# A change to a kernel

A Trainium2 kernel in raw Bass. Each change is traced through the code before it is run; then its result is given, and at the end why.

## The inputs

From the reference program:

~~~python
kernel_name = 'mk_adaln_d1_jaxref_r4_0c9ad8'
~~~

The reference program's inputs, by name, type and shape:

~~~text
L0_attn_X_embed: float32 [2, 4096, 256]
L0_attn_Wq: float32 [256, 256]
L0_attn_bq: float32 [256]
L0_attn_Wk: float32 [256, 256]
L0_attn_bk: float32 [256]
L0_attn_Wv: float32 [256, 256]
L0_attn_bv: float32 [256]
L0_attn_Wo: float32 [256, 256]
L0_attn_bo: float32 [256]
L0_ffn_Wg: float32 [256, 8]
L0_ffn_bg: float32 [8]
L0_ffn_W1: float32 [8, 256, 512]
L0_ffn_b1: float32 [8, 512]
L0_ffn_W2: float32 [8, 512, 256]
L0_ffn_b2: float32 [8, 256]
L0_ffn_gamma: float32 [256]
L0_ffn_beta: float32 [256]
L0_c: float32 [2, 256]
L0_wmod: float32 [256, 1536]
~~~

## The kernel

This version passes the check below. Parts that the changes do not touch are left out, as marked.

~~~python
from contextlib import ExitStack
import concourse.bass as bass
from concourse import mybir
F32 = mybir.dt.float32
BF16 = mybir.dt.bfloat16
ALU = mybir.AluOpType
ACT = mybir.ActivationFunctionType
AX = mybir.AxisListType
P = 128
ROWS = 256
D = 256
DH = 16
GROUPS = D // DH
POS = ROWS * GROUPS
CHUNK = 1024
NCHUNK = POS // CHUNK
TILES = POS // P
NE = 8
FF = 512
NF = FF // P
NB = 2
BLOCKS = NB * 4096 // ROWS
EPS = 1e-5
SLOTS = NCHUNK * TILES
HEAD = ((0, 2), (2, 3), (5, 3))
BODY_FIRST = 8
BODY_ITERS = 4
BATCHES = len(HEAD) + 2 * BODY_ITERS
HI, MID, LO = range(3)
TERMS = ((HI, HI), (HI, MID), (MID, HI), (HI, LO), (LO, HI), (MID, MID), (MID, LO), (LO, MID))
PRE_PIECES = ("h1T", "Q", "K", "V")
HEAD_PIECES = ("h1T", "Wo", "Q", "K", "h2T", "logits", "V", "gT", "b2")
POST_PIECES = tuple(k for k in HEAD_PIECES if k not in PRE_PIECES)
EXPERT_PIECES = ("F01", "F23", "Y")
PER_BLOCK = len(HEAD_PIECES) + NE * len(EXPERT_PIECES)
GATE_LINKS = 8
CONST_LOADS = 19
def piece_no(i, kind, e=0):
    fixed = isinstance(i, int)
    if fixed and i < 1:
        return len(PRE_PIECES) * (i + 1) + PRE_PIECES.index(kind)
    base = 2 * len(PRE_PIECES) + PER_BLOCK * (i - 1)
    kinds = HEAD_PIECES
    if fixed and i >= BLOCKS - 1:
        kinds = POST_PIECES
        base = base - (len(PRE_PIECES) if i >= BLOCKS else 0)
    if kind in EXPERT_PIECES:
        return base + len(kinds) + len(EXPERT_PIECES) * e + EXPERT_PIECES.index(kind)
    return base + kinds.index(kind)
def adaln_layer(nc, x, Wq, bq, Wk, bk, Wv, bv, Wo, bo, Wg, bg, W1, b1, W2, b2, gamma, beta, c, wmod, out):
    with ExitStack() as ctx:
        def sb(name, shape, dt=F32):
            return ctx.enter_context(nc.sbuf_tensor(name, shape, dt))
        def ps(name, shape):
            return ctx.enter_context(nc.psum_tensor(name, shape, F32))
        def sem(name):
            return ctx.enter_context(nc.semaphore(name))
        E = [[sb(f"E{s}{j}", [P, POS]) for j in range(3)] for s in range(2)]
        qT = [sb(f"qT{s}", [P, POS], BF16) for s in range(2)]
        kT = [sb(f"kT{s}", [P, POS], BF16) for s in range(2)]
        wsum = [sb(f"wsum{s}", [P, 3, NCHUNK, 2, 32]) for s in range(2)]
        xin = sb("xin", [P, 2, D])
        h1T = sb("h1T", [P, 2, ROWS])
        qf = sb("qf", [P, 2, ROWS])
        kf = sb("kf", [P, 2, ROWS])
        qparts = sb("qparts", [P, 3, 2, ROWS], BF16)
        kparts = sb("kparts", [P, 3, 2, ROWS], BF16)
        vT = [sb(f"vT{s}", [P, 2, ROWS]) for s in range(2)]
        x1 = [sb(f"x1{s}", [P, 2, D]) for s in range(2)]
        ao = sb("ao", [P, 2, D])
        h2 = sb("h2", [P, 2, D])
        h2T = sb("h2T", [P, 2, ROWS])
        y = sb("y", [P, 2, D])
        w1s = sb("w1s", [P, 2, FF])
        w2s = sb("w2s", [P, NF, D])
        hid = sb("hid", [P, NF, ROWS])
# ... lines 77 to 82 left out
        sa_r, c1a_r, ga_r, sb_r, c1b_r, gscale_r = (sb(f"{n}_r", [P, NB, D]) for n in mod_names)
# ... lines 84 to 88 left out
        nmax = [sb(f"nmax{s}", [P, 3, NCHUNK]) for s in range(2)]
        zc = [sb(f"zc{s}", [P, 3, NCHUNK]) for s in range(2)]
        nall = [sb(f"nall{s}", [P, 3]) for s in range(2)]
        dmax = [sb(f"dmax{s}", [P, 3, NCHUNK]) for s in range(2)]
        emax = [sb(f"emax{s}", [P, 3, NCHUNK]) for s in range(2)]
        zz = [sb(f"zz{s}", [P, 3, NCHUNK]) for s in range(2)]
        zsum = [sb(f"zsum{s}", [P, 3]) for s in range(2)]
        rz = [sb(f"rz{s}", [P, 3]) for s in range(2)]
# ... lines 97 to 111 left out
        S = [ps(f"S{n}", [P, 2, 512]) for n in range(3)]
        R = ps("R", [P, 2, ROWS])
        M = ps("M", [P, 2, ROWS])
        q_dram = nc.dram_tensor("q_dram", [3, GROUPS, DH, ROWS], BF16, kind="Internal").ap()
        k_dram = nc.dram_tensor("k_dram", [3, GROUPS, DH, ROWS], BF16, kind="Internal").ap()
# ... lines 117 to 127 left out
        scr3 = E[1][1][:, 4 * D:6 * D].rearrange("p (b d) -> p b d", b=2)
        waits_passed = sem("waits_passed")
        consts_in = sem("consts_in")
        x_in, x1_in, w1_in, w2_in = sem("x_in"), sem("x1_in"), sem("w1_in"), sem("w2_in")
# ... lines 132 to 134 left out
        c_exp, c_silu, c_link = sem("c_exp"), sem("c_silu"), sem("c_link")
        mod_ready, mod_taken, mod_link, rows_ready = sem("mod_ready"), sem("mod_taken"), sem("mod_link"), sem("rows_ready")
        scores_ready, max_ready, exp_done = sem("scores_ready"), sem("max_ready"), sem("exp_done")
        nall_ready, dmax_ready, emax_ready, zz_ready = sem("nall_ready"), sem("dmax_ready"), sem("emax_ready"), sem("zz_ready")
        zsum_ready, rz_ready, wsum_ready = sem("zsum_ready"), sem("rz_ready"), sem("wsum_ready")
        r_tile_done, r_taken = sem("r_tile_done"), sem("r_taken")
        m_ready, m_taken = sem("m_ready"), sem("m_taken")
        stats = {n: (sem(f"bn_{n}"), sem(f"mean_ready_{n}"), sem(f"ve_ready_{n}"), sem(f"rstd_ready_{n}"),
                     sem(f"norm_ready_{n}")) for n in ("one", "two", "out")}
        h1_scaled, h1_ready, h2_scaled, h2_ready = sem("h1_scaled"), sem("h1_ready"), sem("h2_scaled"), sem("h2_ready")
        hi_ready, rest_ready, mid_ready, q_split, k_split = (sem(n) for n in ("hi_ready", "rest_ready", "mid_ready", "q_split", "k_split"))
        x1_biased, x1_ready, x1_shifted = sem("x1_biased"), sem("x1_ready"), sem("x1_shifted")
        gate_link, lgd_ready, lge_ready, gate_ready = sem("gate_link"), sem("lgd_ready"), sem("lge_ready"), sem("gate_ready")
        out_scaled, out_ready = sem("out_scaled"), sem("out_ready")
        def due(count):
            return not isinstance(count, int) or count > 0
        def on_its_own(eng, count):
            if not isinstance(count, int):
                eng.sem_inc(waits_passed, 1)
        class Chain:
            def __init__(self, eng, s, done):
                self.eng, self.sem, self.done = eng, s, done
            def __call__(self, ins):
                self.done = self.done + 1
                ins.then_inc(self.sem, 1)
                self.eng.wait_ge(self.sem, self.done)
                on_its_own(self.eng, self.done)
        def over_blocks(eng, block):
            block(0, 0, pre=True, att=True, post=False)
            with eng.Fori(0, (BLOCKS - 2) // 2) as pair:
                block(2 * pair + 1, 1, pre=True, att=True, post=True)
                block(2 * pair + 2, 0, pre=True, att=True, post=True)
            block(BLOCKS - 1, 1, pre=False, att=True, post=True)
            block(BLOCKS, 0, pre=False, att=False, post=True)
        def batch_index(i, b):
            return BATCHES * i + b
        def set_of(parity, b):
            return (parity + b) % 2
        def score_buffer(first, slot):
            at = NCHUNK * (first if isinstance(first, int) else BODY_FIRST) + slot
            return at % 3
        def tile_cols(tile):
            return bass.ts(tile, P)
        x_blocks = x.rearrange("b (n t p) d -> (b n) p t d", t=2, p=P)
        out_blocks = out.rearrange("b (n t p) d -> (b n) p t d", t=2, p=P)
        def rows_of_batch(rows, i):
            return rows[:, i // (BLOCKS // NB), :].unsqueeze(1).to_broadcast([P, 2, D])
        def row_of_batch(rows, i):
            return rows[:, i // (BLOCKS // NB), :]
# ... lines 184 to 187 left out
            def cload(dst, src):
                loads[0] += 1
                sp.dma_start(dst, src, allow_slow_non_contiguous=True).then_inc(consts_in, 16)
# ... lines 191 to 203 left out
            def load_expert_up(e):
                sp.dma_start(w1s[:, :, :], W1[e].rearrange("(k p) f -> p k f", p=P)).then_inc(w1_in, 16)
            def load_expert_down(e):
                sp.dma_start(w2s[:, :, :], W2[e].rearrange("(f p) n -> p f n", p=P)).then_inc(w2_in, 16)
# ... lines 208 to 232 left out
            def load_x(n):
                sp.dma_start(xin[:, :, :], x_blocks[n]).then_inc(x_in, 16)
# ... lines 235 to 243 left out
                    def refill(e_done, e_next):
                        sp.wait_ge(m_ready, piece_no(i, "F23", e_done) + 1)
                        on_its_own(sp, piece_no(i, "F23", e_done) + 1)
                        load_expert_up(e_next)
                        sp.wait_ge(m_ready, piece_no(i, "Y", e_done) + 1)
                        on_its_own(sp, piece_no(i, "Y", e_done) + 1)
                        load_expert_down(e_next)
# ... lines 251 to 265 left out
        def _(pe):
            def bank_free(i, kind):
                if due(piece_no(i, kind)):
                    pe.wait_ge(m_taken, piece_no(i, kind))
            def transposes(dst, src):
                for k in range(2):
                    for t in range(2):
                        last = pe.transpose(dst[:, k, t * P:(t + 1) * P], src[:, t, k * P:(k + 1) * P], ident[:, :])
                return last
            def project(w, src, m):
                for k in range(2):
                    last = pe.matmul(M[:, m, :], w[:, k, m * P:(m + 1) * P], src[:, k, :], start=(k == 0), stop=(k == 1))
                return last
            def by_tokens(src, w, t, cols):
                for k in range(2):
                    last = pe.matmul(M[:, t, 0:cols], src[:, k, t * P:(t + 1) * P], w[:, k, :], start=(k == 0), stop=(k == 1))
                return last
            def pre_piece(i, kind, half):
                if half == 0:
                    bank_free(i, kind)
                if kind == "h1T":
                    pe.wait_ge(h1_ready, i + 2)
                    transposes(M, xin).then_inc(m_ready, 1)
                else:
                    if half == 0:
                        pe.wait_ge(m_taken, piece_no(i, "h1T") + 1)
                    last = project({"Q": wq_s, "K": wk_s, "V": wv_s}[kind], h1T, half)
                    if half == 1:
                        last.then_inc(m_ready, 1)
            def post_piece(i, kind, half, parity):
# ... lines 296 to 313 left out
                elif kind == "b2":
                    pe.wait_ge(m_taken, piece_no(i, "gT") + 1)
                    pe.matmul(M[:, 0, :], gT[:, 0:P], b2_s[:, :], start=True, stop=True)
                    pe.matmul(M[:, 1, :], gT[:, P:2 * P], b2_s[:, :], start=True, stop=True).then_inc(m_ready, 1)
            def up_tile(i, e, f):
                kind = "F01" if f < 2 else "F23"
                if f % 2 == 0:
                    pe.wait_ge(w1_in, 16 * (NE * (i - 1) + e + 1))
                    pe.wait_ge(m_taken, piece_no(i, kind, e))
                for k in range(2):
                    last = pe.matmul(M[:, f % 2, :], w1s[:, k, f * P:(f + 1) * P], h2T[:, k, :], start=(k == 0), stop=(k == 1))
                if f % 2 == 1:
                    last.then_inc(m_ready, 1)
            def down_part(i, e, part):
                t, f = part // NF, part % NF
                if part == 0:
                    pe.wait_ge(w2_in, 16 * (NE * (i - 1) + e + 1))
                    pe.wait_ge(m_taken, piece_no(i, "Y", e))
                last = pe.matmul(M[:, t, :], hid[:, f, t * P:(t + 1) * P], w2s[:, f, :], start=(f == 0), stop=(f == NF - 1))
                if part == 2 * NF - 1:
                    last.then_inc(m_ready, 1)
            def scores(i, first, slot, parity):
                n = SLOTS * i + NCHUNK * first + slot
                at_start = isinstance(first, int) and first == 0 and slot < 2
                if due(n - 1 if at_start else n - 2):
                    pe.wait_ge(exp_done, n - 1 if at_start else n - 2)
                tile = first + slot // NCHUNK
                for h in range(2):
                    q0 = (slot % NCHUNK) * CHUNK + h * 512
                    last = pe.matmul(S[score_buffer(first, slot)][:, h, :], kT[parity][:, tile_cols(tile)],
                                     qT[parity][:, q0:q0 + 512], start=True, stop=True)
                last.then_inc(scores_ready, 1)
            def weighted(B, tiles, bset, unit, opens, closes):
                j, half, e = unit // 4, unit // 2 % 2, unit % 2
                if unit == 0:
                    pe.wait_ge(wsum_ready, B + 1)
                for q in range(4):
                    a0 = ((4 * half + q) * 2 + e) * ROWS
                    last = pe.matmul(R[32 * q:32 * q + 32, half, :], wsum[bset][:, j, 2 * half + q // 2, e, :],
                                     E[bset][j][:, a0:a0 + ROWS], start=(opens and unit == 0),
                                     stop=(closes and j == tiles - 1 and e == 1), skip_group_check=True)
                if unit % 4 == 3:
                    last.then_inc(r_tile_done, 1)
            pe.wait_ge(c_silu, 1)
            for b in range(NB):
                for n in range(3):
                    at = 3 * b + n
                    for k in range(2):
                        last = pe.matmul(S[at // 2][:, at % 2, :], cwide[:, k, b, :], wmod_s[:, k, n * 512:(n + 1) * 512],
                                         start=(k == 0), stop=(k == 1))
# ... lines 364 to 367 left out
                    pre_piece(-1, kind, half)
            pe.wait_ge(rows_ready, 1)
            PRE_AT = {(0, 7): ("h1T", 0), (1, 6): ("Q", 0), (1, 7): ("Q", 1), (1, 9): ("K", 0), (1, 10): ("K", 1),
                      (2, 2): ("V", 0), (2, 3): ("V", 1)}
            POST_AT = {(1, 3): ("Wo", 0), (1, 4): ("Wo", 1), (1, 11): ("h2T", 0), (2, 1): ("logits", 0),
                       (2, 7): ("gT", 0), (2, 9): ("b2", 0)}
            UNITS = {5: (0, 1), 6: (2, 3), 9: (4,), 10: (5, 6), 11: (7, 8, 9)}
            LATE_SLOT, LATE_UNITS = 2, (10, 11)
            HEAD_UNITS = ({4: (0, 1), 5: (2, 3), 6: (4, 5), 7: (6, 7)},
                          {5: (0, 1), 8: (2, 3), 11: (4, 5)},
                          {5: (0, 1), 6: (2, 3), 8: (4, 5), 10: (6, 7), 11: (8, 9)})
            HEAD_LATE = ({LATE_SLOT: LATE_UNITS}, {0: (8, 9), 1: (10, 11)}, {0: (6, 7)})
            UP_AT = {0: 0, 1: 1, 3: 2, 4: 3}
            DOWN_AT = {7: (0, 1, 2), 8: (3, 4, 5), 9: (6, 7)}
            def pe_block(i, parity, pre, att, post):
                if att:
                    pe.wait_ge(qk_in, 16 * 2 * len(TERMS) * (i + 1))
                for b, (first, tiles) in enumerate(HEAD):
                    B = batch_index(i, b)
                    before = HEAD[b - 1][1] if b > 0 else 3
                    before2 = HEAD[b - 2][1] if b > 1 else 3
                    for slot in range(NCHUNK * tiles):
                        if att:
                            scores(i, first, slot, parity)
                        if (b < 2 and post) or (b == 2 and att):
                            for unit in HEAD_LATE[b].get(slot, ()):
                                weighted(B - 2, before2, set_of(parity, b), unit, False, b == 1)
                        if (b == 0 and post) or (b > 0 and att):
                            if b == 1 and slot == 5 and post:
                                pe.wait_ge(r_taken, i)
                            for unit in HEAD_UNITS[b].get(slot, ()):
                                weighted(B - 1, before, set_of(parity, b - 1), unit, b == 1, False)
                        if post and (b, slot) in POST_AT:
                            post_piece(i, *POST_AT[b, slot], parity)
                        if pre and (b, slot) in PRE_AT:
                            pre_piece(i, *PRE_AT[b, slot])
                with pe.Fori(0, BODY_ITERS) as it:
                    for h in range(2):
                        b = len(HEAD) + 2 * it + h
                        B = batch_index(i, b)
                        bset = set_of(parity, len(HEAD) + h)
                        first = BODY_FIRST + 6 * it + 3 * h
                        for slot in range(NCHUNK * 3):
                            if att:
                                scores(i, first, slot, parity)
                                if slot == LATE_SLOT:
                                    for unit in LATE_UNITS:
                                        weighted(B - 2, 3, bset, unit, False, False)
                                for unit in UNITS.get(slot, ()):
                                    weighted(B - 1, 3, 1 - bset, unit, False, False)
                            if post and slot in UP_AT:
                                up_tile(i, 2 * it + h, UP_AT[slot])
                            if post:
                                for part in DOWN_AT.get(slot, ()):
                                    down_part(i, 2 * it + h, part)
            over_blocks(pe, pe_block)
        @block.scalar
        def _(act):
            def exp_chunk(i, first, slot, b, bset):
                j, ch = slot // NCHUNK, slot % NCHUNK
                if ch == 0:
                    last_use = TILES * i + first + j - (5 if isinstance(b, int) and b > 0 else 6)
                    if due(last_use + 1):
                        act.wait_ge(r_tile_done, last_use + 1)
                act.wait_ge(max_ready, SLOTS * i + NCHUNK * first + slot + 1)
                nc.scalar.activation(E[bset][j][:, ch * CHUNK:(ch + 1) * CHUNK].rearrange("p (h n) -> p h n", h=2),
                                     S[score_buffer(first, slot)][:, :, :], ACT.Exp, bias=nmax[bset][:, j, ch:ch + 1],
                                     accum_out=zc[bset][:, j, ch:ch + 1]).then_inc(exp_done, 1)
            def exp_maxima(i, b, tiles, bset):
                act.wait_ge(dmax_ready, batch_index(i, b) + 1)
                nc.scalar.activation(emax[bset][:, 0:tiles, :], dmax[bset][:, 0:tiles, :], ACT.Exp).then_inc(emax_ready, 1)
            def pre_take(i, kind, parity):
                act.wait_ge(m_ready, piece_no(i, kind) + 1)
                if kind == "h1T":
                    last = nc.scalar.activation(h1T[:, :, :], M[:, :, :], ACT.Copy)
                else:
                    if kind != "V":
                        if due(i + 1):
                            act.wait_ge(q_split if kind == "Q" else k_split, i + 1)
                    dst, bias, scale = {"Q": (qf, bq_c, 1.0 / D), "K": (kf, bk_c, 1.0), "V": (vT[parity], bv_c, 1.0)}[kind]
                    for m in range(2):
                        last = nc.scalar.activation(dst[:, m, :], M[:, m, :], ACT.Identity, bias=bias[:, m:m + 1], scale=scale)
                last.then_inc(m_taken, 1)
            def post_take(i, kind):
                if kind == "gate exp":
                    act.wait_ge(lgd_ready, i)
                    nc.scalar.activation(lge[:, :, :], lgd[:, :, :], ACT.Exp).then_inc(lge_ready, 1)
                    return
                act.wait_ge(m_ready, piece_no(i, kind) + 1)
                if kind == "h2T":
                    nc.scalar.activation(h2T[:, :, :], M[:, :, :], ACT.Copy).then_inc(m_taken, 1)
                else:
                    nc.scalar.activation(gT[:, :], M[0:NE, 0, :], ACT.Copy).then_inc(m_taken, 1)
            def hidden_take(i, kind, e):
                act.wait_ge(m_ready, piece_no(i, kind, e) + 1)
                for n in range(2):
                    f = (0 if kind == "F01" else 2) + n
                    last = nc.scalar.activation(hid[:, f, :], M[:, n, :], ACT.Relu, bias=b1_c[:, e, f:f + 1])
                last.then_inc(m_taken, 1)
            act.wait_ge(consts_in, 16 * CONST_LOADS)
            nc.scalar.activation(csig, cT, ACT.Exp, scale=-1.0).then_inc(c_exp, 1)
            act.wait_ge(rows_ready, 1)
            for kind in PRE_PIECES:
                pre_take(-1, kind, 0)
            PRE_AT = {(0, 7): "h1T", (1, 6): "Q", (1, 9): "K", (2, 2): "V"}
            POST_AT = {(1, 10): "h2T", (2, 1): "gate exp", (2, 6): "gT"}
            EXPERT_AT = {0: "F01", 3: "F23"}
            def act_block(i, parity, pre, att, post):
                for b, (first, tiles) in enumerate(HEAD):
                    for slot in range(NCHUNK * tiles):
# ... lines 478 to 498 left out
        def _(dve):
            def chunk_max(i, first, slot, bset):
                n = SLOTS * i + NCHUNK * first + slot + 1
                dve.wait_ge(scores_ready, n)
                dve.tensor_reduce(nmax[bset][:, slot // NCHUNK, slot % NCHUNK:slot % NCHUNK + 1],
                                  S[score_buffer(first, slot)][:, :, :], AX.XY, ALU.max, negate=True).then_inc(max_ready, 1)
                return n
            def all_max(done, tiles, bset):
                dve.wait_ge(max_ready, done)
                dve.tensor_reduce(nall[bset][:, 0:tiles], nmax[bset][:, 0:tiles, :], AX.X, ALU.min).then_inc(nall_ready, 1)
            def denominators(B, tiles, bset):
                dve.wait_ge(zz_ready, B + 1)
                dve.tensor_reduce(zsum[bset][:, 0:tiles], zz[bset][:, 0:tiles, :], AX.X, ALU.add).then_inc(zsum_ready, 1)
                dve.wait_ge(zsum_ready, B + 1)
                dve.reciprocal(rz[bset][:, 0:tiles], zsum[bset][:, 0:tiles]).then_inc(rz_ready, 1)
            def layer_stats(name, src, n):
                st, mv, _, _ = ln[name]
                bn_done, mean_ready = stats[name][0:2]
                for t in range(2):
                    dve.bn_stats(st[:, t, :], src[:, t, :]).then_inc(bn_done, 1)
                dve.wait_ge(bn_done, 2 * (n + 1))
                on_its_own(dve, 2 * (n + 1))
                for t in range(2):
                    dve.bn_aggr(mv[:, t, :], st[:, t, :]).then_inc(mean_ready, 1)
            def normalise(name, dst, src, n):
                _, mv, _, rs = ln[name]
                dve.wait_ge(stats[name][1], 2 * (n + 1))
                dve.wait_ge(stats[name][3], n + 1)
                for t in range(2):
                    dve.tensor_scalar(dst[:, t, :], src[:, t, :], mv[:, t, 0:1], rs[:, t:t + 1],
                                      ALU.subtract, ALU.mult).then_inc(stats[name][4], 1)
            def round_part(i, part):
                if part == HI:
                    dve.wait_ge(m_taken, piece_no(i, "K") + 1)
                    if due(i + 1):
                        dve.wait_ge(k_parts_out, 16 * (i + 1))
                        on_its_own(dve, i)
                    dve.tensor_copy(qparts[:, part, :, :], qf[:, :, :])
                    dve.tensor_copy(kparts[:, part, :, :], kf[:, :, :]).then_inc(hi_ready, 1)
                else:
                    dve.wait_ge(rest_ready, i + 2)
                    on_its_own(dve, i)
                    dve.tensor_copy(qparts[:, part, :, :], qf[:, :, :])
                    dve.tensor_copy(kparts[:, part, :, :], kf[:, :, :]).then_inc(mid_ready, 1)
            def residual(i, parity):
                at = piece_no(i, "Wo") + 1
                dve.wait_ge(m_ready, at)
                dve.tensor_tensor(ao[:, :, :], M[:, :, :], rows_of_batch(ga_r, i - 1), ALU.mult).then_inc(m_taken, 1)
                dve.wait_ge(m_taken, at)
                dve.wait_ge(x1_biased, i)
                dve.tensor_tensor(x1[1 - parity][:, :, :], x1[1 - parity][:, :, :], ao[:, :, :], ALU.add).then_inc(x1_ready, 1)
                dve.wait_ge(x1_ready, i)
                layer_stats("two", x1[1 - parity], i - 1)
            def logits(i):
                at = piece_no(i, "logits") + 1
                dve.wait_ge(m_ready, at)
                dve.tensor_tensor(lg[:, :, :], M[:, :, 0:NE], bg_r[:, :].unsqueeze(1).to_broadcast([P, 2, NE]), ALU.add).then_inc(m_taken, 1)
                dve.wait_ge(m_taken, at)
                link = Chain(dve, gate_link, GATE_LINKS * (i - 1))
                link(dve.tensor_reduce(top[:, :], lg[:, :, :], AX.X, ALU.max))
                dve.tensor_tensor(lgd[:, :, :], lg[:, :, :], top[:, :].unsqueeze(2).to_broadcast([P, 2, NE]),
                                  ALU.subtract).then_inc(lgd_ready, 1)
            def routing(i):
                link = Chain(dve, gate_link, GATE_LINKS * (i - 1) + 1)
# ... lines 563 to 574 left out
                dve.tensor_tensor(gate[:, :, :], chosen[:, :, :], grec[:, :].unsqueeze(2).to_broadcast([P, 2, NE]),
                                  ALU.mult).then_inc(gate_ready, 1)
            def start_y(i):
                dve.wait_ge(m_ready, piece_no(i, "b2") + 1)
                dve.tensor_tensor(y[:, :, :], M[:, :, :], h2[:, :, :], ALU.add).then_inc(m_taken, 1)
            def add_expert(i, e):
                at = piece_no(i, "Y", e) + 1
                dve.wait_ge(m_taken, at - 3 if not isinstance(e, int) else at - 1)
                dve.wait_ge(m_ready, at)
                for t in range(2):
                    last = dve.scalar_tensor_tensor(y[:, t, :], M[:, t, :], gate[:, t, bass.ds(e, 1)], y[:, t, :], ALU.mult, ALU.add)
                last.then_inc(m_taken, 1)
            link = Chain(dve, c_link, 0)
            dve.wait_ge(c_exp, 1)
# ... lines 589 to 605 left out
            for b in range(NB):
# ... lines 607 to 621 left out
                link(dve.tensor_tensor(gshift_r[:, b, :], scr3[:, 1, :], beta_r, ALU.mult))
            dve.tensor_scalar(bq_c[:, :], bq_c[:, :], 1.0 / D, None, ALU.mult).then_inc(rows_ready, 1)
            dve.wait_ge(rows_ready, 1)
            round_part(-1, HI)
            round_part(-1, MID)
            def dve_block(i, parity, pre, att, post):
                for b, (first, tiles) in enumerate(HEAD):
                    prev = 3 if b == 0 else HEAD[b - 1][1]
                    done = 0
                    for slot in range(NCHUNK * tiles):
# ... lines 632 to 640 left out
                        if post and (b, slot) == (1, 1):
                            dve.wait_ge(r_tile_done, TILES * i)
                            dve.tensor_tensor(vT[1 - parity][:, :, :], R[:, :, :], vT[1 - parity][:, :, :], ALU.mult).then_inc(r_taken, 1)
                        if post and (b, slot) == (1, 4):
                            residual(i, parity)
# ... lines 646 to 653 left out
                        if pre and (b, slot) == (2, 7):
                            round_part(i, MID)
                        if post and (b, slot) == (2, 9):
                            start_y(i)
                    if att:
                        all_max(done, tiles, set_of(parity, b))
                with dve.Fori(0, BODY_ITERS) as it:
                    for h in range(2):
                        b = len(HEAD) + 2 * it + h
                        bset = set_of(parity, len(HEAD) + h)
                        done = 0
                        for slot in range(NCHUNK * 3):
                            if att:
                                done = chunk_max(i, BODY_FIRST + 6 * it + 3 * h, slot, bset)
                            if att and slot == 2:
                                denominators(batch_index(i, b) - 1, 3, 1 - bset)
                            if post and slot == 10:
                                add_expert(i, 2 * it + h)
                        if att:
                            all_max(done, 3, bset)
                if post:
                    dve.wait_ge(m_taken, piece_no(i, "Y", NE - 1) + 1)
                    layer_stats("out", y, i - 1)
                    _, mv, _, rs = ln["out"]
                    dve.wait_ge(stats["out"][1], 2 * i)
                    dve.wait_ge(x1_shifted, i)
                    for t in range(2):
                        dve.scalar_tensor_tensor(y[:, t, :], y[:, t, :], mv[:, t, 0:1], row_of_batch(gscale_r, i - 1),
                                                 ALU.subtract, ALU.mult).then_inc(out_scaled, 1)
                    dve.wait_ge(out_scaled, 2 * i)
                    dve.wait_ge(stats["out"][3], i)
                    for t in range(2):
                        last = dve.scalar_tensor_tensor(y[:, t, :], y[:, t, :], rs[:, t:t + 1], x1[1 - parity][:, t, :],
                                                        ALU.mult, ALU.add)
                    last.then_inc(out_ready, 1)
            over_blocks(dve, dve_block)
        @block.gpsimd
        def _(pool):
            def max_differences(i, b, tiles, bset):
                pool.wait_ge(nall_ready, batch_index(i, b) + 1)
                pool.tensor_tensor(dmax[bset][:, 0:tiles, :], nall[bset][:, 0:tiles].unsqueeze(2).to_broadcast([P, tiles, NCHUNK]),
                                   nmax[bset][:, 0:tiles, :], ALU.subtract).then_inc(dmax_ready, 1)
            def chunk_sums(B, tiles, bset):
                pool.wait_ge(emax_ready, B + 1)
                pool.tensor_tensor(zz[bset][:, 0:tiles, :], zc[bset][:, 0:tiles, :], emax[bset][:, 0:tiles, :], ALU.mult).then_inc(zz_ready, 1)
            def weights(B, first, tiles, bset):
                pool.wait_ge(rz_ready, B + 1)
                if due(first - 3):
                    pool.wait_ge(r_tile_done, first - 3)
                for e in range(2):
                    last = pool.tensor_tensor(wsum[bset][:, 0:tiles, :, e, DH * e:DH * (e + 1)],
                                              emax[bset][:, 0:tiles, :].unsqueeze(3).to_broadcast([P, tiles, NCHUNK, DH]),
                                              rz[bset][:, 0:tiles].unsqueeze(2).unsqueeze(3).to_broadcast([P, tiles, NCHUNK, DH]),
                                              ALU.mult)
                last.then_inc(wsum_ready, 1)
            def inverse_deviation(name, n):
                _, mv, ve, rs = ln[name]
                _, mean_ready, ve_ready, rstd_ready, _ = stats[name]
                pool.wait_ge(mean_ready, 2 * (n + 1))
                on_its_own(pool, 2 * (n + 1))
                pool.tensor_scalar(ve[:, :], mv[:, :, 1], EPS, None, ALU.add).then_inc(ve_ready, 1)
                pool.wait_ge(ve_ready, n + 1)
                pool.tensor_tensor(rs[:, :], ve[:, :], mhalf[:, :], ALU.pow).then_inc(rstd_ready, 1)
            def scale_rows(name, buf, scale_r, n, scaled):
                pool.wait_ge(stats[name][4], 2 * (n + 1))
                pool.tensor_tensor(buf[:, :, :], buf[:, :, :], rows_of_batch(scale_r, n), ALU.mult).then_inc(scaled, 1)
            def shift_rows(buf, shift_r, n, scaled, ready):
                pool.wait_ge(scaled, n + 1)
                pool.tensor_tensor(buf[:, :, :], buf[:, :, :], rows_of_batch(shift_r, n), ALU.add).then_inc(ready, 1)
            def take_off_high(i):
                pool.wait_ge(hi_ready, i + 2)
                pool.tensor_tensor(qf[:, :, :], qf[:, :, :], qparts[:, HI, :, :], ALU.subtract)
                pool.tensor_tensor(kf[:, :, :], kf[:, :, :], kparts[:, HI, :, :], ALU.subtract).then_inc(rest_ready, 1)
            def low_parts(i):
                pool.wait_ge(mid_ready, i + 2)
                pool.tensor_tensor(qparts[:, LO, :, :], qf[:, :, :], qparts[:, MID, :, :], ALU.subtract).then_inc(q_split, 1)
                pool.tensor_tensor(kparts[:, LO, :, :], kf[:, :, :], kparts[:, MID, :, :], ALU.subtract).then_inc(k_split, 1)
            def bias_residual(i, parity):
                pool.wait_ge(x1_in, 16 * i)
                pool.tensor_tensor(x1[1 - parity][:, :, :], x1[1 - parity][:, :, :], rows_of_batch(gabo_r, i - 1), ALU.add).then_inc(x1_biased, 1)
            def shift_residual(i, parity):
                pool.tensor_tensor(x1[1 - parity][:, :, :], x1[1 - parity][:, :, :], rows_of_batch(gshift_r, i - 1), ALU.add).then_inc(x1_shifted, 1)
            pool.memset(mhalf[:, :], -0.5)
            pool.memset(wsum[0][:, :, :, :, :], 0.0)
            pool.memset(wsum[1][:, :, :, :, :], 0.0)
            pool.memset(earlier[:, :, :], 1.0)
            pool.memset(ident[:, :], 0.0).then_inc(ident_zeroed, 1)
            pool.wait_ge(ident_zeroed, 1)
            pool.affine_select(out=earlier[:, :, :], in_=earlier[:, :, :], compare_op=ALU.is_gt, fill=0.0, base=0,
                               pattern=[[1, NE], [-1, NE]], channel_multiplier=0)
            pool.affine_select(out=ident[:, :], in_=ident[:, :], compare_op=ALU.not_equal, fill=1.0, base=0,
                               pattern=[[-1, P]], channel_multiplier=1).then_inc(consts_ready, 1)
            pool.wait_ge(consts_ready, 1)
            inverse_deviation("one", 0)
            pool.wait_ge(rows_ready, 1)
            scale_rows("one", xin, c1a_r, 0, h1_scaled)
            shift_rows(xin, sa_r, 0, h1_scaled, h1_ready)
            take_off_high(-1)
            low_parts(-1)
            def pool_block(i, parity, pre, att, post):
                for b, (first, tiles) in enumerate(HEAD):
                    before = HEAD[b - 1][1] if b > 0 else 3
                    B = batch_index(i, b)
                    weigh = (b == 0 and post) or (b > 0 and att)
                    if b == 0 and pre:
                        inverse_deviation("one", i + 1)
                    if weigh:
                        chunk_sums(B - 1, before, set_of(parity, b - 1))
                    if b == 0 and pre:
                        scale_rows("one", xin, c1a_r, i + 1, h1_scaled)
                    if weigh:
                        weights(B - 1, TILES * i + first - before, before, set_of(parity, b - 1))
                    if b == 0 and pre:
                        shift_rows(xin, sa_r, i + 1, h1_scaled, h1_ready)
# ... lines 768 to 771 left out
                        scale_rows("two", h2, c1b_r, i - 1, h2_scaled)
                        shift_rows(h2, sb_r, i - 1, h2_scaled, h2_ready)
                        shift_residual(i, parity)
                    if b == 2 and pre:
                        take_off_high(i)
                        low_parts(i)
                    if att:
                        max_differences(i, b, tiles, set_of(parity, b))
                if att:
                    with pool.Fori(0, BODY_ITERS) as it:
                        for h in range(2):
                            b = len(HEAD) + 2 * it + h
                            bset = set_of(parity, len(HEAD) + h)
                            chunk_sums(batch_index(i, b) - 1, 3, 1 - bset)
                            weights(batch_index(i, b) - 1, TILES * i + BODY_FIRST + 6 * it + 3 * h - 3, 3, 1 - bset)
                            max_differences(i, b, 3, bset)
                if post:
                    inverse_deviation("out", i - 1)
            over_blocks(pool, pool_block)
_INS = ['L0_attn_X_embed', 'L0_attn_Wq', 'L0_attn_bq', 'L0_attn_Wk', 'L0_attn_bk', 'L0_attn_Wv', 'L0_attn_bv', 'L0_attn_Wo', 'L0_attn_bo', 'L0_ffn_Wg', 'L0_ffn_bg', 'L0_ffn_W1', 'L0_ffn_b1', 'L0_ffn_W2', 'L0_ffn_b2', 'L0_ffn_gamma', 'L0_ffn_beta', 'L0_c', 'L0_wmod']
_OUT = ((2, 4096, 256), "float32")
def kernel(**inputs):
# ... lines 794 to 799 left out
    for name in _INS:
        a = _np.ascontiguousarray(inputs[name])
        arrays[f"in_{name}"] = a
        args.append(nc.dram_tensor(f"in_{name}", a.shape, _mybir.dt.from_np(a.dtype), kind="ExternalInput").ap())
    out = nc.dram_tensor("out", _OUT[0], _mybir.dt.from_np(_np.dtype(_OUT[1])), kind="ExternalOutput").ap()
# ... lines 805 to 808 left out
~~~

## The check

Each version is built for the chip and then run in the instruction-level simulator with its race detector on. The run must end, and the outputs must be finite and agree with the reference within bounds. A version can fail by a data race, a semaphore race, a deadlock, NaN or inf, wrong values, a read of memory that it has not written, or a refusal by the build. The simulator fills memory that was never written with NaN and refuses most reads of bytes that still belong to an earlier tile. The race detector takes semaphore waits and drains, with what follows from them, as order. Queue order serves between TensorE's matmuls and transposes, except in the row-tile case below; on another engine it does not order a compute instruction's write after an earlier compute instruction's read, whatever the distance. It also counts as data races, when nothing orders them, two engines on one PSUM bank and 32-partition quadrant, reads included; two matmuls from different row tiles of one tiling mode into one bank and quadrant; and two Pool instructions in which different Q7 cores both read or both write the same 16 partitions, the cores being counted from each operand's start partition. A wait on an engine's compute instruction covers its earlier compute instructions. Most reads of SBUF or PSUM bytes last written under another tensor's name are refused, padding included.

## Change 1, to the kernel above

~~~diff
--- before.py
+++ after.py
@@ -22,10 +22,12 @@
 BLOCKS = NB * 4096 // ROWS
 EPS = 1e-5
 SLOTS = NCHUNK * TILES
+QUARTER = POS // 4
 HEAD = ((0, 2), (2, 3), (5, 3))
 BODY_FIRST = 8
 BODY_ITERS = 4
 BATCHES = len(HEAD) + 2 * BODY_ITERS
+POOL_STEPS = 3 + 3 * 2 * BODY_ITERS
 HI, MID, LO = range(3)
 TERMS = ((HI, HI), (HI, MID), (MID, HI), (HI, LO), (LO, HI), (MID, MID), (MID, LO), (LO, MID))
 PRE_PIECES = ("h1T", "Q", "K", "V")
@@ -58,7 +60,9 @@
         E = [[sb(f"E{s}{j}", [P, POS]) for j in range(3)] for s in range(2)]
         qT = [sb(f"qT{s}", [P, POS], BF16) for s in range(2)]
         kT = [sb(f"kT{s}", [P, POS], BF16) for s in range(2)]
-        wsum = [sb(f"wsum{s}", [P, 3, NCHUNK, 2, 32]) for s in range(2)]
+        wsum = [sb(f"wsum{s}", [P, 3, NCHUNK, 3 * DH]) for s in range(2)]
+        pool_sum = sb("pool_sum", [P, QUARTER])
+        ones_col = sb("ones_col", [P, 32])
         xin = sb("xin", [P, 2, D])
         h1T = sb("h1T", [P, 2, ROWS])
         qf = sb("qf", [P, 2, ROWS])
@@ -67,7 +71,6 @@
         kparts = sb("kparts", [P, 3, 2, ROWS], BF16)
         vT = [sb(f"vT{s}", [P, 2, ROWS]) for s in range(2)]
         x1 = [sb(f"x1{s}", [P, 2, D]) for s in range(2)]
-        ao = sb("ao", [P, 2, D])
         h2 = sb("h2", [P, 2, D])
         h2T = sb("h2T", [P, 2, ROWS])
         y = sb("y", [P, 2, D])
@@ -138,6 +141,7 @@
         nall_ready, dmax_ready, emax_ready, zz_ready = sem("nall_ready"), sem("dmax_ready"), sem("emax_ready"), sem("zz_ready")
         zsum_ready, rz_ready, wsum_ready = sem("zsum_ready"), sem("rz_ready"), sem("wsum_ready")
         r_tile_done, r_taken = sem("r_tile_done"), sem("r_taken")
+        pool_scaled, pool_steps, pool_sum_used = sem("pool_scaled"), sem("pool_steps"), sem("pool_sum_used")
         m_ready, m_taken = sem("m_ready"), sem("m_taken")
         stats = {n: (sem(f"bn_{n}"), sem(f"mean_ready_{n}"), sem(f"ve_ready_{n}"), sem(f"rstd_ready_{n}"),
                      sem(f"norm_ready_{n}")) for n in ("one", "two", "out")}
@@ -349,11 +353,17 @@
                     pe.wait_ge(wsum_ready, B + 1)
                 for q in range(4):
                     a0 = ((4 * half + q) * 2 + e) * ROWS
-                    last = pe.matmul(R[32 * q:32 * q + 32, half, :], wsum[bset][:, j, 2 * half + q // 2, e, :],
+                    last = pe.matmul(R[32 * q:32 * q + 32, half, :], wsum[bset][:, j, 2 * half + q // 2, DH * (1 - e):DH * (3 - e)],
                                      E[bset][j][:, a0:a0 + ROWS], start=(opens and unit == 0),
                                      stop=(closes and j == tiles - 1 and e == 1), skip_group_check=True)
                 if unit % 4 == 3:
                     last.then_inc(r_tile_done, 1)
+            def add_pool_sum(i):
+                pe.wait_ge(pool_steps, POOL_STEPS * i)
+                for q in range(4):
+                    last = pe.matmul(R[32 * q:32 * q + 32, 0, :], ones_col[:, :], pool_sum[:, q * ROWS:(q + 1) * ROWS],
+                                     start=False, stop=False, skip_group_check=True)
+                last.then_inc(pool_sum_used, 1)
             pe.wait_ge(c_silu, 1)
             for b in range(NB):
                 for n in range(3):
@@ -371,12 +381,13 @@
                       (2, 2): ("V", 0), (2, 3): ("V", 1)}
             POST_AT = {(1, 3): ("Wo", 0), (1, 4): ("Wo", 1), (1, 11): ("h2T", 0), (2, 1): ("logits", 0),
                        (2, 7): ("gT", 0), (2, 9): ("b2", 0)}
-            UNITS = {5: (0, 1), 6: (2, 3), 9: (4,), 10: (5, 6), 11: (7, 8, 9)}
+            UNITS = {5: (1, 2), 6: (3,), 9: (5, 6), 10: (7,), 11: (9,)}
             LATE_SLOT, LATE_UNITS = 2, (10, 11)
             HEAD_UNITS = ({4: (0, 1), 5: (2, 3), 6: (4, 5), 7: (6, 7)},
                           {5: (0, 1), 8: (2, 3), 11: (4, 5)},
                           {5: (0, 1), 6: (2, 3), 8: (4, 5), 10: (6, 7), 11: (8, 9)})
             HEAD_LATE = ({LATE_SLOT: LATE_UNITS}, {0: (8, 9), 1: (10, 11)}, {0: (6, 7)})
+            POOL_SUM_SLOT = 7
             UP_AT = {0: 0, 1: 1, 3: 2, 4: 3}
             DOWN_AT = {7: (0, 1, 2), 8: (3, 4, 5), 9: (6, 7)}
             def pe_block(i, parity, pre, att, post):
@@ -395,6 +406,8 @@
                         if (b == 0 and post) or (b > 0 and att):
                             if b == 1 and slot == 5 and post:
                                 pe.wait_ge(r_taken, i)
+                            if b == 0 and slot == POOL_SUM_SLOT:
+                                add_pool_sum(i)
                             for unit in HEAD_UNITS[b].get(slot, ()):
                                 weighted(B - 1, before, set_of(parity, b - 1), unit, b == 1, False)
                         if post and (b, slot) in POST_AT:
@@ -429,6 +442,12 @@
                     last_use = TILES * i + first + j - (5 if isinstance(b, int) and b > 0 else 6)
                     if due(last_use + 1):
                         act.wait_ge(r_tile_done, last_use + 1)
+                    if not isinstance(b, int):
+                        act.wait_ge(pool_steps, POOL_STEPS * i + 3 * (b - 3) + j + 1)
+                    elif b == 0 and due(i):
+                        act.wait_ge(pool_steps, POOL_STEPS * i - 2 + j)
+                    elif b == 2 and j == 2 and due(i):
+                        act.wait_ge(pool_steps, POOL_STEPS * i)
                 act.wait_ge(max_ready, SLOTS * i + NCHUNK * first + slot + 1)
                 nc.scalar.activation(E[bset][j][:, ch * CHUNK:(ch + 1) * CHUNK].rearrange("p (h n) -> p h n", h=2),
                                      S[score_buffer(first, slot)][:, :, :], ACT.Exp, bias=nmax[bset][:, j, ch:ch + 1],
@@ -506,7 +525,13 @@
             def all_max(done, tiles, bset):
                 dve.wait_ge(max_ready, done)
                 dve.tensor_reduce(nall[bset][:, 0:tiles], nmax[bset][:, 0:tiles, :], AX.X, ALU.min).then_inc(nall_ready, 1)
+            def max_differences(B, tiles, bset):
+                dve.wait_ge(nall_ready, B + 1)
+                dve.tensor_tensor(dmax[bset][:, 0:tiles, :], nall[bset][:, 0:tiles].unsqueeze(2).to_broadcast([P, tiles, NCHUNK]),
+                                  nmax[bset][:, 0:tiles, :], ALU.subtract).then_inc(dmax_ready, 1)
             def denominators(B, tiles, bset):
+                dve.wait_ge(emax_ready, B + 1)
+                dve.tensor_tensor(zz[bset][:, 0:tiles, :], zc[bset][:, 0:tiles, :], emax[bset][:, 0:tiles, :], ALU.mult).then_inc(zz_ready, 1)
                 dve.wait_ge(zz_ready, B + 1)
                 dve.tensor_reduce(zsum[bset][:, 0:tiles], zz[bset][:, 0:tiles, :], AX.X, ALU.add).then_inc(zsum_ready, 1)
                 dve.wait_ge(zsum_ready, B + 1)
@@ -542,11 +567,11 @@
                     dve.tensor_copy(kparts[:, part, :, :], kf[:, :, :]).then_inc(mid_ready, 1)
             def residual(i, parity):
                 at = piece_no(i, "Wo") + 1
+                dve.wait_ge(x1_biased, i)
                 dve.wait_ge(m_ready, at)
-                dve.tensor_tensor(ao[:, :, :], M[:, :, :], rows_of_batch(ga_r, i - 1), ALU.mult).then_inc(m_taken, 1)
+                dve.tensor_tensor(y[:, :, :], M[:, :, :], rows_of_batch(ga_r, i - 1), ALU.mult).then_inc(m_taken, 1)
                 dve.wait_ge(m_taken, at)
-                dve.wait_ge(x1_biased, i)
-                dve.tensor_tensor(x1[1 - parity][:, :, :], x1[1 - parity][:, :, :], ao[:, :, :], ALU.add).then_inc(x1_ready, 1)
+                dve.tensor_tensor(x1[1 - parity][:, :, :], x1[1 - parity][:, :, :], y[:, :, :], ALU.add).then_inc(x1_ready, 1)
                 dve.wait_ge(x1_ready, i)
                 layer_stats("two", x1[1 - parity], i - 1)
             def logits(i):
@@ -657,6 +682,7 @@
                             start_y(i)
                     if att:
                         all_max(done, tiles, set_of(parity, b))
+                        max_differences(batch_index(i, b), tiles, set_of(parity, b))
                 with dve.Fori(0, BODY_ITERS) as it:
                     for h in range(2):
                         b = len(HEAD) + 2 * it + h
@@ -671,6 +697,7 @@
                                 add_expert(i, 2 * it + h)
                         if att:
                             all_max(done, 3, bset)
+                            max_differences(batch_index(i, b), 3, bset)
                 if post:
                     dve.wait_ge(m_taken, piece_no(i, "Y", NE - 1) + 1)
                     layer_stats("out", y, i - 1)
@@ -689,23 +716,30 @@
             over_blocks(dve, dve_block)
         @block.gpsimd
         def _(pool):
-            def max_differences(i, b, tiles, bset):
-                pool.wait_ge(nall_ready, batch_index(i, b) + 1)
-                pool.tensor_tensor(dmax[bset][:, 0:tiles, :], nall[bset][:, 0:tiles].unsqueeze(2).to_broadcast([P, tiles, NCHUNK]),
-                                   nmax[bset][:, 0:tiles, :], ALU.subtract).then_inc(dmax_ready, 1)
-            def chunk_sums(B, tiles, bset):
-                pool.wait_ge(emax_ready, B + 1)
-                pool.tensor_tensor(zz[bset][:, 0:tiles, :], zc[bset][:, 0:tiles, :], emax[bset][:, 0:tiles, :], ALU.mult).then_inc(zz_ready, 1)
             def weights(B, first, tiles, bset):
                 pool.wait_ge(rz_ready, B + 1)
                 if due(first - 3):
                     pool.wait_ge(r_tile_done, first - 3)
-                for e in range(2):
-                    last = pool.tensor_tensor(wsum[bset][:, 0:tiles, :, e, DH * e:DH * (e + 1)],
-                                              emax[bset][:, 0:tiles, :].unsqueeze(3).to_broadcast([P, tiles, NCHUNK, DH]),
-                                              rz[bset][:, 0:tiles].unsqueeze(2).unsqueeze(3).to_broadcast([P, tiles, NCHUNK, DH]),
-                                              ALU.mult)
-                last.then_inc(wsum_ready, 1)
+                pool.tensor_tensor(wsum[bset][:, 0:tiles, :, DH:2 * DH],
+                                   emax[bset][:, 0:tiles, :].unsqueeze(3).to_broadcast([P, tiles, NCHUNK, DH]),
+                                   rz[bset][:, 0:tiles].unsqueeze(2).unsqueeze(3).to_broadcast([P, tiles, NCHUNK, DH]),
+                                   ALU.mult).then_inc(wsum_ready, 1)
+            def clear_sum(i):
+                if due(i):
+                    pool.wait_ge(pool_sum_used, i)
+                    on_its_own(pool, i)
+                pool.memset(pool_sum[:, :], 0.0).then_inc(pool_steps, 3)
+            def add_tile(i, n, B, j, bset):
+                step = POOL_STEPS * i + 3 + n
+                part = E[bset][j][:, 0:2 * QUARTER].rearrange("p (c g e r) -> p c g e r", c=2, g=2, e=2)[:, :, :, 0, :]
+                weight = wsum[bset][:, j, 0:2, DH].unsqueeze(2).unsqueeze(3).to_broadcast([P, 2, 2, ROWS])
+                sums = pool_sum[:, :].rearrange("p (c g r) -> p c g r", c=2, g=2)
+                if j == 0:
+                    pool.wait_ge(wsum_ready, B + 1)
+                pool.tensor_tensor(part, part, weight, ALU.mult).then_inc(pool_scaled, 1)
+                pool.wait_ge(pool_scaled, (POOL_STEPS - 3) * i + n + 1)
+                pool.wait_ge(pool_steps, step)
+                pool.tensor_tensor(sums, sums, part, ALU.add).then_inc(pool_steps, 1)
             def inverse_deviation(name, n):
                 _, mv, ve, rs = ln[name]
                 _, mean_ready, ve_ready, rstd_ready, _ = stats[name]
@@ -734,13 +768,15 @@
             def shift_residual(i, parity):
                 pool.tensor_tensor(x1[1 - parity][:, :, :], x1[1 - parity][:, :, :], rows_of_batch(gshift_r, i - 1), ALU.add).then_inc(x1_shifted, 1)
             pool.memset(mhalf[:, :], -0.5)
-            pool.memset(wsum[0][:, :, :, :, :], 0.0)
-            pool.memset(wsum[1][:, :, :, :, :], 0.0)
+            pool.memset(wsum[0][:, :, :, :], 0.0)
+            pool.memset(wsum[1][:, :, :, :], 0.0)
+            pool.memset(ones_col[:, :], 0.0)
             pool.memset(earlier[:, :, :], 1.0)
             pool.memset(ident[:, :], 0.0).then_inc(ident_zeroed, 1)
             pool.wait_ge(ident_zeroed, 1)
             pool.affine_select(out=earlier[:, :, :], in_=earlier[:, :, :], compare_op=ALU.is_gt, fill=0.0, base=0,
                                pattern=[[1, NE], [-1, NE]], channel_multiplier=0)
+            pool.memset(ones_col[:, 0:DH], 1.0)
             pool.affine_select(out=ident[:, :], in_=ident[:, :], compare_op=ALU.not_equal, fill=1.0, base=0,
                                pattern=[[-1, P]], channel_multiplier=1).then_inc(consts_ready, 1)
             pool.wait_ge(consts_ready, 1)
@@ -757,8 +793,6 @@
                     weigh = (b == 0 and post) or (b > 0 and att)
                     if b == 0 and pre:
                         inverse_deviation("one", i + 1)
-                    if weigh:
-                        chunk_sums(B - 1, before, set_of(parity, b - 1))
                     if b == 0 and pre:
                         scale_rows("one", xin, c1a_r, i + 1, h1_scaled)
                     if weigh:
@@ -775,16 +809,16 @@
                     if b == 2 and pre:
                         take_off_high(i)
                         low_parts(i)
-                    if att:
-                        max_differences(i, b, tiles, set_of(parity, b))
+                    if b == 1 and att:
+                        clear_sum(i)
                 if att:
                     with pool.Fori(0, BODY_ITERS) as it:
                         for h in range(2):
                             b = len(HEAD) + 2 * it + h
                             bset = set_of(parity, len(HEAD) + h)
-                            chunk_sums(batch_index(i, b) - 1, 3, 1 - bset)
                             weights(batch_index(i, b) - 1, TILES * i + BODY_FIRST + 6 * it + 3 * h - 3, 3, 1 - bset)
-                            max_differences(i, b, 3, bset)
+                            for j in range(3):
+                                add_tile(i, 3 * (2 * it + h) + j, batch_index(i, b) - 1, j, 1 - bset)
                 if post:
                     inverse_deviation("out", i - 1)
             over_blocks(pool, pool_block)
~~~

### Trace

1. Hunks in order.
- Constants: `QUARTER` = 4096/4 = 1024; `POOL_STEPS` = 3 + 24 = 27.
- Buffers: `wsum` becomes [P, 3, 4, 48]; `pool_sum` [P, 1024] and `ones_col` [P, 32] are new; `ao` goes. Semaphores `pool_scaled`, `pool_steps`, `pool_sum_used` are new.
- PE: `weighted` slices `wsum` by `DH * (1 - e):DH * (3 - e)`; `add_pool_sum` writes R half 0; `UNITS` loses 0, 4 and 8; a call is added at b = 0, slot 7.
- ACT: `exp_chunk` gains waits on `pool_steps`.
- DVE: `max_differences` and the `zz` product move here; `residual` uses `y` in place of `ao`, its `x1_biased` wait now first.
- Pool: `max_differences` and `chunk_sums` go; `weights` is one write; `clear_sum` and `add_tile` are new; the memsets change; the body adds three `add_tile` calls per batch.

2. Space: `pool_sum` adds 4096 B and `ones_col` 128 B. `wsum` shrinks by 2 × 768 = 1536 B and `ao` frees 2048 B. Growth is 640 B per partition; the total cannot be formed from the printed lines.

3. Slice layout: for e = 0, `wsum[..., 16:48]` is weights then zeros; for e = 1, `0:32` is zeros then weights. Pool writes columns 16:32 and the memset zeroed the rest. This matches the old padded 32-column operands, so the values are right once written.

4. Which product moved to Pool? Unit = 4j + 2·half + e, so units 0, 4, 8 are half 0, e = 0. `part` covers columns 0:2048 with e = 0, starting at 0, 512, 1024, 1536, the same as `a0` for q = 0..3. The weight chunk c equals q // 2. `ones_col` has ones in 0:16, so the sum lands in the e = 0 rows of each quadrant. The algebra closes.

5. Coverage of batches: body batch b = 3..10 runs `add_tile` for batch b − 1, that is 2..9. On PE, `UNITS` gives 1,2,3,5,6,7,9 and `LATE_UNITS` 10, 11. Batch 10 goes through `HEAD_UNITS[0]` with all units, batch 9's late units through `HEAD_LATE[0]`. No product is lost or doubled.

6. ACT waits for reuse of E: batch b, tile j reuses batch b − 2, added as n = 3(b − 4) + j, after which `pool_steps` = 27i + 3 + n + 1 = 27i + 3(b − 3) + j + 1. That is the value waited for. At b = 3 the values 27i + 1..3 come from the clear. For b = 0, 27i − 2 + j is the end of batch 9's tile j. At b = 2, j = 2, 27i covers batch 9's third tile. Overwrites of scaled data are closed.

7. DVE moves: does rewriting `nmax` or `nall` two batches later follow the new DVE read? `denominators` waits `emax_ready` B + 1, and ACT raised that after waiting `dmax_ready`; the order exists through ACT. `zc` is rewritten after ACT waits `max_ready`, from a DVE instruction later than the product. `zz` is covered by the `zsum_ready` wait.

8. `emax` and `rz` are read by Pool's `weights`(B); the old order ran through Pool's later `dmax` and `zz` instructions. Now ACT's batch B + 2 exps wait `r_tile_done` for batch B, but that orders Pool only if PE itself waited for `wsum_ready` of B. This moves the question to PE.

9. Does PE still wait for `wsum_ready` before reading `wsum`? The only wait is in `weighted`: `if unit == 0: pe.wait_ge(wsum_ready, B + 1)`, and the diff leaves that condition alone. Old `UNITS[5]` was `(0, 1)`, so unit 0 came first. New `UNITS[5]` is `(1, 2)`, and no body slot or late list holds 0. For batches 2..9 no call reaches the wait. The head calls still do: `HEAD_UNITS` contains unit 0 in all three entries.

10. Run block 0, first body trip, b = 3. The last wait taken was for batch 1, in head b = 2 slot 5: `wsum_ready` ≥ 2. At slot 5, unit 1 reads `wsum[set of batch 2][:, 0, 0:2, 0:32]`, which Pool writes in `weights`(2), raising `wsum_ready` to 3. Nothing here asks for 3.

11. Could another wait carry the order? `scores` at slot 5 waits `exp_done` for slots up to 2 of batch 3. ACT's `pool_steps` wait there is 27i + 1, met by `clear_sum` in head b = 1, before `weights`(2). At slot 9 it has passed at most 27i + 3 for b = 3. In a middle trip, b = 6, the waits ask for batch 4's adds (up to 27i + 12), which Pool does before `weights`(5). `max_ready` and `dmax_ready` come from DVE, whose `emax_ready` wait does not involve `weights` of the current batch. `w1_in`, `w2_in` and `m_taken` orders concern loads and M. The PE body is fully printed; ACT's body loop is left out, but the diff's only ACT change is in `exp_chunk`.

12. So Pool's write and PE's read of the same `wsum` bytes are unordered in every body batch, on different engines. In time, too, Pool must wait `rz_ready`, produced after DVE's slot 2 of the same batch, so stale weights are possible. The Trainium skill's overview page says engines run in parallel and synchronize only through semaphores.

13. Remaining places. `add_pool_sum` waits 27i, the full total of blocks before i, and `clear_sum` waits `pool_sum_used` i: closed. `add_tile` waits its own `pool_scaled` before reading `part` and `pool_steps` before each add. `ones_col`'s second memset follows the `ident_zeroed` wait, which covers the first. Pool touches no PSUM. For `y` in `residual`, the store side in `sp_block` is left out and is not judged.

14. Forecast: the lost `wsum_ready` wait is certain on every schedule from the first body batch, ahead of any output comparison. Wrong values could follow from stale weights, but the race detector should report the unordered access to `wsum` first.

Verdict before the run: it fails with a data race (chance of passing: 4 in 100).

### Result

The version failed with a data race.

~~~text
RaceCondition: Single-core race (core 0)
READ(wsum0) without proper synchronization with prior op WRITE(wsum0) which is Pool instruction #34, but this READ is only synchronized with Pool instructions through #31.
Prior Instruction I-6677 :  PL TensorTensor wait:S[r_tile_done]>=R[Pool_tmp_6674] out=[dt.float32@wsum0_set+16:[[576, 128], [48, 12], [1, 16]]] in=[dt.float32@emax0_set:[[12, 128], [1, 12], [0, 16]], dt.float32@rz0_set:[[3, 128], [1, 3], [0, 4], [0, 16]]] op=AluOpType.mult  update:S[wsum_ready]++1
Current Instruction I-801 :  PE Matmult out=[dt.float32@R_set:[[512, 32], [1, 256]]] in=[dt.float32@E00_set+256:[[4096, 128], [1, 256]], dt.float32@wsum0_set:[[576, 128], [1, 32]]] start_tensor_calc=False stop_tensor_calc=False tile_size=(128, 32) tile_position=(0, 0) 
~~~

## Trying a fix

Steps 9 to 12 found this fault. The message's READ, Matmult I-801 on `wsum0` columns 0:32 and `E00` from 256, is body unit 1. The WRITE, Pool TensorTensor I-6677 (#34), is the one in `weights`; PE is synchronized only through #31. The wait must guard unit 1 too.

~~~diff
--- before.py
+++ after.py
@@ -350,5 +350,5 @@
             def weighted(B, tiles, bset, unit, opens, closes):
                 j, half, e = unit // 4, unit // 2 % 2, unit % 2
-                if unit == 0:
+                if unit < 2:
                     pe.wait_ge(wsum_ready, B + 1)
                 for q in range(4):
~~~

Body unit 1 now waits for `wsum_ready` of its batch before any read of its weights, which also restores the order for `emax` and `E`. Head batches merely repeat a satisfied wait after unit 0. Pool's `weights` needs older tiles and DVE's work through slot 2 of the same body batch, whose scores PE issues before slot 5, so no deadlock appears. The remaining risk is a hidden second fault, such as the reuse of `y` against the unprinted store code; the early `x1_biased` wait likely covers it. Chance of passing: 86 in 100.

The patched version passed the check.

The pass confirms that the wait before unit 1 closes the race and that no second fault was behind it in the check (not run on a chip). It cures the fault and keeps the whole change. The try's clause that the wait "also restores the order for `emax` and `E`" is false, because neither order was lost. PE's `exp_done` wait in `scores` covers ACT's writes of `E` for batches 2 to 9 before PE reads them. ACT's `pool_steps` waits cover Pool's reads of `emax` for batches 2 to 9, since `add_tile` follows `weights` on Pool, and the other batches keep the wait at unit 0. In the head the extra wait repeats the one that unit 0 took. No other printed place needs mending. That the `x1_biased` wait protects `y` from the store was a guess at left-out lines; the pass shows only that the order exists.

## Why change 1 failed

The deciding rule is the check's: a read on one engine of what another wrote needs a semaphore wait that covers that write, directly or through other waits. The Trainium skill's overview page agrees that engines synchronize only through semaphores. Before the change, `UNITS[5]` began with unit 0, so the guarded wait came first. On a chip (not run) PE may use the stale weights of two batches earlier, since `weights` waits for `rz_ready`, produced after DVE's slot 2 of the same body batch.

The trace in hindsight. The forecast was right, and for the right cause; steps 9 and 10 decided it. Step 5 is false in one detail: "Batch 10 goes through `HEAD_UNITS[0]` with all units". `HEAD_UNITS[0]` holds units 0 to 7; units 8 to 11 come from `HEAD_LATE[1]`. Its finding, that no product is lost, still holds. Step 8 is incomplete: it is right about `r_tile_done`, but its "This moves the question to PE" passes over ACT's new `pool_steps` waits, which already order the rewrite of `emax`, and through `emax_ready` that of `rz`, after Pool's `weights` for batches 2 to 9. The other numbers recount correctly, among them 640 B, 27i + 12 and 27i - 2 + j. Step 11 partly rested on the ACT body loop that is left out; the message settles that doubt. Step 13 left `y` against the store open; the patched version keeps that change, so the checker accepts it.

To carry over. When a change moves work units off an engine's schedule, check whether a wait was guarded by one of the removed units, and whether the first remaining unit still reaches it or another wait carries the same order.
